# Graph message passing with edge MLP, aggregation and layer-normalised node update

A Trainium2 kernel in raw Bass, and a series of changes to it. Each change is traced through the code, then its result is given.

`edge_path` walks 403 units of 512 edges. The sync queue loads edge attributes, gpsimd gathers node rows into `hx`, the tensor engine runs both edge layers, and scalar and vector split activations into high and low parts. Seven units form a window that one-hot matmuls sum in bank 6 or 7; the window is then copied out, transposed back into that bank and added into `aggT` by `window_add`. After most windows a node tile runs in the same bank through `up`, `norm`, `turn`, `down` and `finish`, and sync stores it to `out`. Explicit semaphores order all engines, and a flag selects a general path when destinations do not fit the windows.

## The inputs

The reference program's inputs, by name, type and shape:

~~~text
x: float32 [6250, 256]
src: int32 [206250]
dst: int32 [206250]
edge_attr_65: float32 [206250, 65]
L0_gnn_W_e1: float32 [256, 64]
L0_gnn_b_e1: float32 [256]
L0_gnn_W_e2: float32 [256, 256]
L0_gnn_b_e2: float32 [256]
L0_gnn_W_le: float32 [256, 256]
L0_gnn_b_le: float32 [256]
L0_gnn_W_g1: float32 [256, 256]
L0_gnn_b_g1: float32 [256]
L0_gnn_ln_g: float32 [256]
L0_gnn_ln_b: float32 [256]
L0_gnn_W_g2: float32 [256, 256]
L0_gnn_b_g2: float32 [256]
~~~

## The kernel

This version passes the check below. Parts that the changes do not touch are left out, as marked.

~~~python
import concourse.bass as bass
from concourse import mybir
from contextlib import ExitStack
F32 = mybir.dt.float32
F32R = mybir.dt.float32r
I32 = mybir.dt.int32
ALU = mybir.AluOpType
ACT = mybir.ActivationFunctionType
AX = mybir.AxisListType
N = 6250
E = 206250
D = 256
F = 64
EPS = 1e-05
P = 128
NT = 49
NP = NT * P
LAST = N - (NT - 1) * P
ST = 125
NS = E // ST
TILES = (E + P - 1) // P
FULL = E // P
TAIL = E - FULL * P
UNITS = TILES // 4
GU = 7
GROUPS = (UNITS + GU - 1) // GU
GE = GU * 4 * P
TOP = NP - P
NR = 3
NX = 4
NW = 1
NM = 4
FUSE = 7
SPLIT = 9
EDGES = 1
LATE = 8
FIRST = 8
ASIDE = 4
COUNT = 12
OWN = 9
HOLD = 2
NXT = 3
TILE_AFTER = {g: 6 * ((g - 3) // GU) + (g - 3) % GU for g in range(3, GROUPS) if (g - 3) % GU < GU - 1}
NEED = 8
NODE_GROUPS = [(4 * g, min(4, NT - 4 * g)) for g in range((NT + 3) // 4)]
def gnn(nc, x, src, dst, src_m, dst_m, pol_m, pol, first, attrT, W_e1T, b_e1, b_e1r, W_e2, b_e2, W_leT, b_le,
        W_g1T, b_g1, ln_g, ln_b, W_g2T, b_g2, out):
    ctx = ExitStack()
    with ctx:
        tables = nc.dram_tensor("gather_table", [NP, D], F32, kind="Internal").ap()
        aggd = nc.dram_tensor("aggregate_table", [NP + P, D], F32, kind="Internal").ap()
        def sb(name, shape, dt=F32, c=ctx):
            return c.enter_context(nc.sbuf_tensor(name, shape, dt))
        def sem(name, c=ctx):
            return c.enter_context(nc.semaphore(name))
        bank = [ctx.enter_context(nc.psum_tensor(f"bank{i}", [P, 512], F32)) for i in range(8)]
# ... lines 57 to 85 left out
        def setup(c):
# ... lines 87 to 127 left out
            def weights(eng):
                for dst_ap, src_ap in loads:
                    eng.dma_start(dst_ap, src_ap).then_inc(s_w, 16)
            def indices(eng):
                eng.wait_ge(s_z, 3)
                for dst_ap, src_ap in edges:
                    eng.dma_start(dst_ap, src_ap).then_inc(s_i, 16)
            def gpsimd(eng):
                eng.memset(dst_i[:, FULL:TILES], 2 * NP).then_inc(s_z, 1)
                eng.memset(sidx[:, FULL:TILES], 0).then_inc(s_z, 1)
                eng.memset(gt[:, FULL:TILES], 0.0).then_inc(s_z, 1)
                eng.memset(ones[:, :], 1.0).then_inc(s_m, 1)
                eng.memset(onr[:, :].bitcast(F32), 1.0).then_inc(s_m, 1)
                eng.memset(c2r[:, :].bitcast(F32), 0.0).then_inc(s_m, 1)
                eng.memset(g1r[:, :].bitcast(F32), 0.0).then_inc(s_m, 1)
                eng.memset(g2r[:, :].bitcast(F32), 0.0).then_inc(s_m, 1)
                eng.memset(w1r[:, 1, :].bitcast(F32), 0.0).then_inc(s_m, 1)
                eng.iota(iota_i[:, :], pattern=[[1, P]], base=0, channel_multiplier=0).then_inc(s_io, 1)
# ... lines 146 to 149 left out
            def fuse(eng):
                eng.wait_ge(s_w, 16 * len(loads))
                for k in range(2):
                    for m in range(2):
# ... lines 154 to 159 left out
            def count_bad(eng):
                eng.wait_ge(s_bad, 1)
                eng.wait_ge(s_m, 6)
                eng.matmul(bank[6][0:1, D:D + 1], bad[:, 0:1], ones[:, 0:1], start=True, stop=True).then_inc(s_f, 1)
            n = [0]
            def link(eng, ins):
                n[0] += 1
                ins.then_inc(s_v, 1)
                eng.wait_ge(s_v, n[0])
            def vector(eng):
                eng.wait_ge(s_io, 2)
                eng.tensor_copy(iota[:, :], iota_i[:, :])
                yield
                eng.wait_ge(s_w, 16 * len(loads))
                eng.wait_ge(s_m, 6)
                eng.tensor_copy(w1r[0:F, 0, :], w1[0:F, :])
# ... lines 176 to 180 left out
                eng.tensor_tensor(w1r[32:33, 1, :], btmp[32:33, :], btmr[32:33, :].bitcast(F32),
                                  ALU.subtract).then_inc(s_wt, 1)
                yield
                eng.wait_ge(s_c, 1)
# ... lines 185 to 190 left out
                eng.tensor_tensor(wcr[:, 1, :, :], wc[:, :, :], wcr[:, 0, :, :].bitcast(F32),
                                  ALU.subtract).then_inc(s_wt, 1)
                yield
            def slots_and_gates(eng):
                w = 4 * GU
                m = FULL // w
                sv = slot[:, 0:m * w].rearrange("p (g k) -> p g k", k=w)
                bv = base[:, 0:m].rearrange("p (g k) -> p g k", k=1).broadcast_to([P, m, w])
                eng.wait_ge(s_i, 16 * len(edges))
                eng.tensor_copy(base[:, :], first_i[:, :])
                link(eng, eng.tensor_copy(slot[:, :], dst_i[:, :]))
# ... lines 202 to 211 left out
                yield
            def aside(eng):
                eng.memset(low2[:, :], 0.0)
                eng.tensor_copy(need[:, 3:GROUPS], need_i[:, :, :].rearrange("p a b -> p (a b)")[:, 0:GROUPS - 3])
                yield
                link(eng, eng.tensor_copy(g1r[0:1, :], bg1[:, :]))
                eng.tensor_tensor(g1r[32:33, :], bg1[:, :], g1r[0:1, :].bitcast(F32), ALU.subtract)
                yield
                link(eng, eng.tensor_copy(g2r[0:1, :], bg2[:, :]))
                eng.tensor_tensor(g2r[32:33, :], bg2[:, :], g2r[0:1, :].bitcast(F32), ALU.subtract).then_inc(s_gb, 1)
                yield
                eng.tensor_reduce(low2[:, 0:1], slot[:, 0:FULL], axis=AX.X, op=ALU.max)
# ... lines 224 to 229 left out
                eng.tensor_copy(low2[0:TAIL, 2:3], slot[0:TAIL, FULL:TILES])
                link(eng, eng.tensor_copy(low2[0:TAIL, 3:4], slot[0:TAIL, FULL:TILES]))
                yield
                link(eng, eng.tensor_scalar(low2[:, 0:4:2], low2[:, 0:4:2], 0.0, None, ALU.is_gt))
                eng.tensor_scalar(low2[:, 4:5], low2[:, 4:5], 0.0, None, ALU.is_lt)
                link(eng, eng.tensor_scalar(low2[:, 1:4:2], low2[:, 1:4:2], float(1 - P), None, ALU.is_lt))
                eng.tensor_reduce(bad[:, 0:1], low2[:, :], axis=AX.X, op=ALU.max).then_inc(s_bad, 1)
                yield
            def flag(eng):
                eng.wait_ge(s_f, 1)
                eng.tensor_copy(flag_i[:, :], bank[6][0:1, D:D + 1]).then_inc(s_fl, 1)
            return {"weights": weights, "indices": indices, "gpsimd": gpsimd, "fuse": fuse, "count_bad": count_bad,
                    "vector": vector, "edges": slots_and_gates, "aside": aside, "flag": flag, "s_i": s_i, "n_i": 16 * len(edges), "s_w": s_w,
                    "n_w": 16 * len(loads)}
        s_x = [sem(f"s_x{i}") for i in range(len(NODE_GROUPS))]
        def nodes(c, tag, s_o1, s_o, again, cx):
            h = sb(f"h{tag}", [P, 2, 4, D], F32, c)
            nb = sb(f"nb{tag}", [P, NT], F32, c)
            x_sb = sb(f"x_sb{tag}", [P, NT, D], F32, cx)
            G = len(NODE_GROUPS)
            s_z = sem(f"s_z{tag}", c)
            s_bl = sem(f"s_bl{tag}", c)
            s_st = sem(f"s_st{tag}", c)
            s_ag = sem(f"s_ag{tag}", c)
            s_sq = sem(f"s_sq{tag}", c)
# ... lines 255 to 261 left out
            def loads(eng):
                for g, (t, n) in enumerate(NODE_GROUPS[:-1]):
                    eng.dma_start(x_sb[:, t:t + n, :],
                                  x[t * P:(t + n) * P, :].rearrange("(t p) d -> p t d", p=P)).then_inc(s_x[g], 16)
                    if g == 0:
                        eng.dma_start(ble[:, :], b_le[None, :].broadcast_to([P, D])).then_inc(s_bl, 16)
                eng.wait_ge(s_z, 1)
                eng.dma_start(x_sb[0:LAST, NT - 1, :], x[(NT - 1) * P:N, :]).then_inc(s_x[-1], 16)
            def stores(eng):
                for g, (t, n) in enumerate(NODE_GROUPS):
# ... lines 272 to 274 left out
                    yield g
            def vector(eng):
                eng.memset(x_sb[96:P, NT - 1, :], 0.0).then_inc(s_z, 1)
                def finish_group(g):
# ... lines 279 to 375 left out
        def part(u):
            return raw[:, (u // 2) % NR, 512 * (u % 2):512 * (u % 2) + 512]
        def loaded(eng, u):
            eng.wait_ge(r_load[(u // 2) % NR], 32 * ((u // 2) // NR + 1))
        def load_raw(eng, n):
            w = min(1024, E - 1024 * n)
            for r in (0, F):
                eng.dma_start(raw[r:r + F, n % NR, 0:w], attrT[1:1 + F, 1024 * n:1024 * n + w]).then_inc(r_load[n % NR], 16)
# ... lines 384 to 388 left out
        def raw_low(eng, u):
            loaded(eng, u)
            eng.wait_ge(r_rh, u + 1)
            eng.tensor_tensor(rlo[F:P, u % NM, :], part(u)[F:P], rhi[F:P, u % NM, :].bitcast(F32),
                              ALU.subtract).then_inc(r_rl, 1)
        def nodes_again():
            with ExitStack() as c:
                s_ob = sem("s_ob", c)
                b = nodes(c, "b", s_ob, s_ob, 1, c)
                block = c.enter_context(nc.Block())
                @block.sync
                def _(eng):
                    eng.wait_ge(n_o, 16 * NT)
                    b["loads"](eng)
                    for _ in b["stores"](eng):
                        pass
                    eng.wait_ge(s_ob, 16 * len(NODE_GROUPS))
                @block.scalar
                def _(eng):
                    for _ in b["scalar"](eng):
                        pass
                @block.gpsimd
                def _(eng):
                    for _ in b["gpsimd"](eng):
                        pass
                @block.tensor
                def _(eng):
                    for _ in b["tensor"](eng):
                        pass
                @block.vector
                def _(eng):
                    eng.wait_ge(n_o, 16 * NT)
                    for _ in b["vector"](eng):
                        pass
        def edge_path():
            with ExitStack() as c:
                a = setup(c)
                mhl = sb("mhl", [P, 2, 4, 2, D], F32R, c)
                mh = mhl[:, :, :, 0, :]
                ml = mhl[:, :, :, 1, :]
                with ExitStack() as cx:
                    b = nodes(c, "a", s_o1, s_oa, 0, cx)
                hh = sb("hh", [P, 2, 2, 512], F32R, c)
                hl = sb("hl", [P, 2, 2, 512], F32R, c)
# ... lines 433 to 436 left out
                hn = sb("hn", [P, 2, D], F32, c)
                rt = sb("rt", [P, 2, 2, P], F32, c)
                hx = sb("hx", [P, NX, 4, D], F32, c)
                away = b["h"][:, 1, :, :].rearrange("p (a b) (c d) -> p a (b c) d", a=2, c=2)
# ... lines 441 to 450 left out
                r_sg = sem("r_sg", c)
                r_ev = sem("r_ev", c)
                n_x = [sem(f"n_x{i}", c) for i in range(NXT)]
                n_up = sem("n_up", c)
                n_st = sem("n_st", c)
                n_ag = sem("n_ag", c)
                n_sq = sem("n_sq", c)
                n_rs = sem("n_rs", c)
                n_hn = sem("n_hn", c)
                n_tu = sem("n_tu", c)
                n_rt = sem("n_rt", c)
                n_dn = sem("n_dn", c)
                n_y = sem("n_y", c)
                r_tr = sem("r_tr", c)
                r_ad = sem("r_ad", c)
                LA = [bank[0], bank[1]]
                LB = [bank[2], bank[3], bank[4], bank[5]]
                SG = [bank[6], bank[7]]
                def after(t):
                    return min(GU * (t // 6) + t % 6 + 3, GROUPS - 1)
                def home(t):
                    return LA[0] if t == NT - 1 else SG[after(t) % 2]
                def rows(t):
                    return LAST if t == NT - 1 else P
                def seeds(u):
                    return u - 1 + u // 2
                block = c.enter_context(nc.Block())
                @block.sync
                def _(eng):
                    def x_load(t):
                        if t >= NXT:
                            eng.wait_ge(n_o, 16 * (t - NXT + 1))
                        eng.dma_start(xt[0:rows(t), t % NXT, :], x[t * P:t * P + rows(t), :]).then_inc(n_x[t % NXT], 16)
                    def store(t):
                        eng.wait_ge(n_y, t + 1)
                        eng.dma_start(out[t * P:t * P + rows(t), :], xt[0:rows(t), t % NXT, :]).then_inc(n_o, 16)
                    b["loads"](eng)
                    a["weights"](eng)
                    load_raw(eng, 0)
                    for g in b["stores"](eng):
                        if g == EDGES:
                            a["indices"](eng)
                        if g == LATE:
                            load_raw(eng, 1)
                    load_raw(eng, 2)
                    eng.dma_start(wg1[:, :, :], W_g1T.rearrange("(k p) n -> p k n", p=P)).then_inc(s_wg, 16)
                    eng.dma_start(wg2[:, :, :], W_g2T.rearrange("(k p) n -> p k n", p=P)).then_inc(s_wg, 16)
                    eng.wait_ge(s_o1, 16 * FIRST)
                    for t in range(NXT):
                        x_load(t)
                    place = {(GU * g + 23) // 2: t for g, t in TILE_AFTER.items()}
                    done = 0
                    for n in range(NR, (UNITS + 1) // 2):
                        eng.wait_ge(r_rl, 2 * (n - NR) + 2)
                        load_raw(eng, n)
                        if n in place:
                            done = place[n] + 1
                            if done >= 2:
                                x_load(done + 1)
                            store(done - 1)
                    for t in range(done, NT):
                        if t >= 1 and t + 2 < NT:
                            x_load(t + 2)
                        store(t)
                @block.gpsimd
                def _(eng):
                    a["gpsimd"](eng)
                    for _ in b["gpsimd"](eng):
                        pass
                    eng.wait_ge(a["s_i"], a["n_i"])
                    eng.wait_ge(s_o1, 16 * FIRST)
                    eng.wait_ge(s_oa, 16 * (len(NODE_GROUPS) - FIRST))
                    for u in range(UNITS):
                        if u >= NX and u % NW == 0:
                            eng.wait_ge(r_t, 2 * (u + NW - 1 - NX) + 2)
                        for j in range(4):
                            t = 4 * u + j
                            eng.indirect_dma_start(out=hx[:, u % NX, j, :], out_offset=None, in_=tables,
                                                   in_offset=bass.IndirectOffsetOnAxis(ap=sidx[:, t:t + 1], axis=0)
                                                   ).then_inc(r_hx[t % (4 * NX)], 16)
                @block.scalar
                def _(eng):
# ... lines 533 to 538 left out
                    def seed(u):
                        eng.wait_ge(r_ml, 2 * (u - 2) + 2)
                        for q in range(u % 2, 2):
                            eng.copy(LB[(2 * u + q) % 4][:, :].rearrange("p (j n) -> p j n", j=2),
                                     c2[:, :].rearrange("p (a n) -> p a n", a=1).broadcast_to([P, 2, D])).then_inc(r_sd, 1)
                    def message_high(u, q):
                        if u >= 2:
# ... lines 546 to 563 left out
                    def window_out(g):
                        eng.wait_ge(r_sg, min(GU * g + GU, UNITS))
                        if g >= 2:
                            eng.wait_ge(r_tr, g - 1)
                        eng.copy(agw[:, g % 2, :], SG[g % 2][:, 0:D]).then_inc(r_ev, 1)
                    def root(t):
                        eng.wait_ge(n_ag, t + 1)
                        eng.activation(rs[:, t:t + 1], mv[:, t:t + 1, 1], ACT.Sqrt, bias=eps[:, 0:1]).then_inc(n_sq, 1)
                    def lift(t):
                        eng.wait_ge(n_tu, t + 1)
                        if t == 0:
                            eng.wait_ge(a["s_w"], a["n_w"])
                        if t >= 2:
                            eng.wait_ge(n_dn, t - 1)
# ... lines 578 to 589 left out
                    eng.wait_ge(s_sl, 1)
                    eng.wait_ge(b["s_hb"], len(NODE_GROUPS) - 1)
                    onehot(0)
                    onehot_end(0)
                    raw_high(eng, 2)
                    eng.wait_ge(s_wt, 2)
                    for u in range(UNITS):
                        if u + 1 < UNITS:
# ... lines 598 to 623 left out
                def _(eng):
                    def hidden_low(u):
                        if u >= 2:
                            eng.wait_ge(r_l2, 2 * (u - 2) + 2)
                        for k in range(2):
                            eng.wait_ge(r_hh, 2 * u + k + 1)
                            eng.scalar_tensor_tensor(out=hl[:, u % 2, k, :], in0=LA[k][:, :], scalar=0.0,
                                                     in1=hh[:, u % 2, k, :].bitcast(F32),
                                                     op0=ALU.max, op1=ALU.subtract).then_inc(r_hl, 1)
                    def total(u, q):
                        eng.wait_ge(r_l2, 2 * u + q + 1)
                        for j in range(2):
                            t = 4 * u + 2 * q + j
                            eng.wait_ge(r_hx[t % (4 * NX)], 16 * (t // (4 * NX) + 1))
                            b = LB[(2 * u + q) % 4][:, D * j:D * j + D]
                            last = eng.scalar_tensor_tensor(out=b, in0=b, scalar=gt[:, t:t + 1],
                                                            in1=hx[:, u % NX, 2 * q + j, :],
                                                            op0=ALU.mult, op1=ALU.add)
                        last.then_inc(r_t, 1)
                    def message_low(u):
                        if u >= 2:
                            eng.wait_ge(r_sg, u - 1)
                        for q in range(2):
                            eng.wait_ge(r_mh, 2 * u + q + 1)
                            eng.scalar_tensor_tensor(out=ml[:, u % 2, 2 * q:2 * q + 2, :],
                                                     in0=LB[(2 * u + q) % 4][:, :].rearrange("p (j n) -> p j n", j=2),
                                                     scalar=0.0,
                                                     in1=mh[:, u % 2, 2 * q:2 * q + 2, :].bitcast(F32),
                                                     op0=ALU.max, op1=ALU.subtract).then_inc(r_ml, 1)
                    def window_add(g):
                        b0 = eng.value_load(base_i[0:1, g:g + 1], min_val=0, max_val=TOP)
                        eng.wait_ge(r_tr, g + 1)
                        if g == 0:
                            eng.wait_ge(b["s_e"], len(NODE_GROUPS))
                        if g >= 1:
                            eng.wait_ge(r_ad, g)
                        to = aggT[:, :, bass.ds(b0, P)]
                        eng.tensor_tensor(to, to, SG[g % 2][:, D:D + 2 * P].rearrange("p (k n) -> p k n", k=2),
                                          ALU.add).then_inc(r_ad, 1)
                    def stats(t):
                        eng.wait_ge(n_up, t + 1)
                        eng.bn_stats(st[:, t, :], home(t)[:, 0:D]).then_inc(n_st, 1)
                    def moments(t):
                        eng.wait_ge(n_st, t + 1)
                        eng.bn_aggr(mv[:, t, :], st[:, t, :]).then_inc(n_ag, 1)
                    def invert(t):
                        eng.wait_ge(n_sq, t + 1)
                        eng.reciprocal(rs[:, t:t + 1], rs[:, t:t + 1]).then_inc(n_rs, 1)
                    def norm(t):
                        eng.wait_ge(n_rs, t + 1)
                        if t >= 2:
                            eng.wait_ge(n_tu, t - 1)
                        eng.tensor_scalar(hn[:, t % 2, :], home(t)[:, 0:D], mv[:, t, 0:1], rs[:, t:t + 1],
                                          ALU.subtract, ALU.mult).then_inc(n_hn, 1)
                    def finish(t):
                        eng.wait_ge(n_dn, t + 1)
                        eng.wait_ge(n_x[t % NXT], 16 * (t // NXT + 1))
                        r = rows(t)
                        eng.tensor_tensor(xt[0:r, t % NXT, :], home(t)[0:r, 0:D], xt[0:r, t % NXT, :],
                                          ALU.add).then_inc(n_y, 1)
                    eng.memset(rlo[0:F, :, :].bitcast(F32), 1.0).then_inc(r_one, 1)
                    own = a["vector"](eng)
                    for step in b["vector"](eng):
                        if OWN <= step < OWN + 3:
                            next(own)
                    for _ in own:
                        pass
                    raw_low(eng, 0)
                    raw_low(eng, 1)
                    own = a["edges"](eng)
                    next(own)
                    next(own)
                    aside = a["aside"](eng)
                    hidden_low(0)
                    for _ in own:
                        pass
                    raw_low(eng, 2)
                    for u in range(UNITS):
                        t = TILE_AFTER.get(u // GU - 1)
                        if u + 1 < UNITS:
                            hidden_low(u + 1)
                        if u % GU == 4 and t is not None:
                            stats(t)
                        if u % GU == 5 and t is not None:
                            norm(t)
                        total(u, 0)
                        if u % GU == 4 and t is not None:
                            moments(t)
                        total(u, 1)
                        if u % GU == 0 and u // GU - 2 in TILE_AFTER:
                            finish(TILE_AFTER[u // GU - 2])
                        if u + 3 < UNITS:
                            raw_low(eng, u + 3)
                        message_low(u)
                        if u % GU == 4 and t is not None:
                            invert(t)
                        if u % GU == 1 and u >= GU:
                            window_add(u // GU - 1)
                        if u >= ASIDE:
                            next(aside, None)
                        if u == COUNT + 1:
                            a["flag"](eng)
                    stats(NT - 3)
                    moments(NT - 3)
                    window_add(GROUPS - 1)
                    invert(NT - 3)
                    norm(NT - 3)
                    for t in (NT - 2, NT - 1):
                        stats(t)
                        moments(t)
                    for t in (NT - 2, NT - 1):
                        invert(t)
                        norm(t)
                    finish(NT - 3)
                    finish(NT - 2)
                    finish(NT - 1)
                @block.tensor
                def _(eng):
                    c2w = c2r[:, :].rearrange("p (a n) -> p a n", a=1).broadcast_to([P, 2, D])
                    def first_layer(u):
                        eng.wait_ge(r_rl, u + 1)
                        if u == 0:
                            eng.wait_ge(r_one, 1)
                            eng.wait_ge(s_wt, 1)
                        for k in range(2):
                            if u >= 1:
                                eng.wait_ge(r_hl, 2 * (u - 1) + k + 1)
                            eng.matmul(LA[k][:, :], w1r[:, 0, k * P:k * P + P], rhi[:, u % NM, :], start=True, stop=False)
                            eng.matmul(LA[k][:, :], w1r[:, 1, k * P:k * P + P], rlo[:, u % NM, :],
                                       start=False, stop=True).then_inc(r_l1, 1)
                    def second_layer(u):
                        eng.wait_ge(r_hh, 2 * u + 2)
                        eng.wait_ge(r_hl, 2 * u + 2)
                        if u == 0:
                            eng.wait_ge(s_wt, 2)
                        if u == 1:
                            eng.wait_ge(b["s_e"], len(NODE_GROUPS))
                        for q in range(2):
                            seeded = u >= 2 and (q == 1 or u % 2 == 0)
                            if seeded:
                                eng.wait_ge(r_sd, seeds(u) - 1 + q)
# ... lines 765 to 779 left out
                    def segment(u):
                        g = u // GU
                        eng.wait_ge(r_ml, 2 * u + 2)
                        eng.wait_ge(r_oh, u + 1)
                        if u % GU == 0 and g - 2 in TILE_AFTER:
                            eng.wait_ge(n_y, TILE_AFTER[g - 2] + 1)
                        elif u % GU == 0 and g >= 2:
                            eng.wait_ge(r_ad, g - 1)
                        if u == 2 * GU:
                            eng.wait_ge(s_fl, 1)
                        ends = u % GU == GU - 1 or u == UNITS - 1
                        for j in range(4):
                            for i in range(2):
                                last = eng.matmul(SG[g % 2][:, 0:D], oh[:, u % 3, j, :], mhl[:, u % 2, j, i, :],
                                                  start=(u % GU == 0 and j == 0 and i == 0), stop=(ends and j == 3 and i == 1))
                        last.then_inc(r_sg, 1)
                    def window_turn(g):
                        eng.wait_ge(r_ev, g + 1)
                        for k in range(2):
                            last = eng.transpose(SG[g % 2][:, D + k * P:D + k * P + P], agw[:, g % 2, k * P:k * P + P], ident[:, :])
                        last.then_inc(r_tr, 1)
                    def up(t, k):
                        if k == 0:
                            if t == 0:
                                eng.wait_ge(s_wg, 32)
                                eng.wait_ge(s_gb, 1)
                            eng.wait_ge(r_ad, after(t) + 1)
                            eng.matmul(home(t)[:, 0:D], onr[:, :], g1r[:, :], start=True, stop=False)
                        last = eng.matmul(home(t)[:, 0:D], aggT[:, k, t * P:t * P + P], wg1[:, k, :], start=False, stop=(k == 1))
                        if k == 1:
                            last.then_inc(n_up, 1)
                    def turn(t):
                        eng.wait_ge(n_hn, t + 1)
                        for k in range(2):
                            last = eng.transpose(home(t)[:, D + k * P:D + k * P + P], hn[:, t % 2, k * P:k * P + P], ident[:, :])
                        last.then_inc(n_tu, 1)
                    def down(t, k):
                        if k == 0:
                            eng.wait_ge(n_rt, t + 1)
                            eng.matmul(home(t)[:, 0:D], onr[:, :], g2r[:, :], start=True, stop=False)
                        last = eng.matmul(home(t)[:, 0:D], rt[:, t % 2, k, :], wg2[:, k, :], start=False, stop=(k == 1))
                        if k == 1:
                            last.then_inc(n_dn, 1)
                    for g in b["tensor"](eng):
                        if g == FUSE:
                            a["fuse"](eng)
                    first_layer(0)
                    for u in range(UNITS):
                        t = TILE_AFTER.get(u // GU - 1)
                        if u + 1 < UNITS:
                            first_layer(u + 1)
                        if u % GU == 0 and u // GU - 2 in TILE_AFTER:
                            down(TILE_AFTER[u // GU - 2], 1)
                        second_layer(u)
                        if u >= 1:
                            segment(u - 1)
                        if u % GU == 1 and u >= GU:
                            window_turn(u // GU - 1)
                        if u % GU == 2 and t is not None:
                            up(t, 0)
                        if u % GU == 3 and t is not None:
                            up(t, 1)
                        if u % GU == 5 and t is not None:
                            turn(t)
                        if u % GU == 6 and t is not None:
                            down(t, 0)
                        if u == COUNT:
                            a["count_bad"](eng)
                    segment(UNITS - 1)
                    window_turn(GROUPS - 1)
                    turn(NT - 3)
                    for t in (NT - 2, NT - 1):
                        up(t, 0)
# ... lines 853 to 860 left out
        def general_path(tag):
            with ExitStack() as c:
# ... lines 863 to 890 left out
                with nc.Block() as block:
                    @block.vector
                    def _(eng):
                        eng.memset(zz[:, :, :], 0.0).then_inc(s0, 1)
                        eng.wait_ge(s2, 1)
                        eng.tensor_copy(tr[:, :], tr_i[:, :])
                    @block.gpsimd
                    def _(eng):
                        eng.memset(low[:, :], 1.0).then_inc(s1, 1)
                        eng.iota(tr_i[:, :], pattern=[[0, 1]], base=NP, channel_multiplier=1).then_inc(s2, 1)
                        eng.wait_ge(s1, 1)
                        eng.affine_select(out=low[:, :], in_=low[:, :], compare_op=ALU.is_gt, fill=0.0,
                                          base=0, pattern=[[-1, P]], channel_multiplier=1)
                    @block.sync
                    def _(eng):
                        eng.wait_ge(s0, 1)
                        for t in range(0, NT + 1, 2):
                            eng.dma_start(aggd[t * P:(t + 2) * P, :].rearrange("(t p) d -> p t d", p=P),
                                          zz[:, :, :]).then_inc(s3, 16)
                        eng.wait_ge(s3, 16 * len(range(0, NT + 1, 2)))
                sl = sem(f"s_l{tag}", c)
                sg = sem(f"s_ga{tag}", c)
# ... lines 913 to 921 left out
                with nc.Fori(0, NS) as i:
                    with nc.Block() as block:
                        @block.sync
                        def _(eng):
                            for s in every:
                                eng.sem_clear(s)
                        @block.gpsimd
                        def _(eng):
                            eng.dma_reset(range(sg.num, sg.num + 1))
                            eng.dma_reset(range(s_sc.num, s_sc.num + 1))
                            eng.sem_clear(sg)
                            eng.sem_clear(s_sc)
                    with nc.Block() as block:
                        @block.sync
                        def _(eng):
                            e0 = i * ST
                            eng.dma_start(raw[:, :], attrT[1:1 + F, bass.ds(e0, ST)]).then_inc(sl, 16)
                            eng.dma_start(pl[:, :], pol[bass.ds(e0, ST)][:, None]).then_inc(sl, 16)
                            eng.dma_start(si[:, :], src[bass.ds(e0, ST)][:, None]).then_inc(sl, 16)
                            eng.dma_start(di[:, :], dst[bass.ds(e0, ST)][:, None]).then_inc(sl, 16)
                            eng.dma_start(dbi[:, :], dst[bass.ds(e0, ST)][None, :].broadcast_to([ST, ST])).then_inc(sl, 16)
                        @block.gpsimd
                        def _(eng):
                            eng.wait_ge(sl, 80)
                            eng.indirect_dma_start(out=hx[:, :], out_offset=None, in_=tables,
                                                   in_offset=bass.IndirectOffsetOnAxis(ap=si[:, 0:1], axis=0)).then_inc(sg, 16)
                            eng.wait_ge(s_ss, 1)
                            eng.indirect_dma_start(out=aggd,
                                                   out_offset=bass.IndirectOffsetOnAxis(ap=ti[:, 0:1], axis=0),
                                                   in_=ssum[:, :], in_offset=None, compute_op=ALU.add).then_inc(s_sc, 16)
                            eng.wait_ge(s_sc, 16)
                        @block.tensor
                        def _(eng):
                            eng.wait_ge(sl, 80)
                            for k in range(2):
                                last = eng.matmul(bank[k][:, 0:ST], w1[0:F, k * P:k * P + P], raw[:, :], start=True, stop=True)
                            last.then_inc(s_l1, 1)
                            eng.wait_ge(s_hid, 1)
                            for k in range(2):
                                eng.matmul(bank[2][0:ST, 0:D], hid[:, k, :], wc[:, k, :], start=(k == 0), stop=False)
                            eng.matmul(bank[2][0:ST, 0:D], ones[0:1, 0:ST], c2[0:1, :], start=False, stop=True).then_inc(s_l2, 1)
                            eng.wait_ge(s_ms, 1)
                            eng.matmul(bank[3][0:ST, 0:D], eq[:, :], msr[:, :], start=True, stop=True).then_inc(s_sum, 1)
                        @block.scalar
                        def _(eng):
                            eng.wait_ge(s_l1, 1)
                            for k in range(2):
                                last = eng.activation(hid[:, k, :], bank[k][:, 0:ST], ACT.Relu, bias=b1[:, k:k + 1])
                            last.then_inc(s_hid, 1)
# ... lines 971 to 1002 left out
                    def _(eng):
                        for t in range(NT):
                            if t >= 2:
                                eng.wait_ge(s_at, t - 1)
                            eng.dma_start(ag[:, t % 2, :], aggd[t * P:(t + 1) * P, :]).then_inc(s_al[t % 2], 16)
                    @block.tensor
                    def _(eng):
                        for t in range(NT):
                            eng.wait_ge(s_al[t % 2], 16 * (t // 2 + 1))
                            if t >= 2:
                                eng.wait_ge(s_ad, t - 1)
                            for k in range(2):
                                last = eng.transpose(bank[t % 2][:, k * P:k * P + P], ag[:, t % 2, k * P:k * P + P], ident[:, :])
                            last.then_inc(s_at, 1)
                    @block.vector
                    def _(eng):
                        for t in range(NT):
                            eng.wait_ge(s_at, t + 1)
                            to = aggT[:, :, t * P:(t + 1) * P]
                            eng.tensor_tensor(to, bank[t % 2][:, 0:2 * P].rearrange("p (k n) -> p k n", k=2), to,
                                              ALU.add).then_inc(s_ad, 1)
        def node_update():
            with ExitStack() as c:
# ... lines 1026 to 1043 left out
                def _(eng):
                    for t in range(NT):
                        r = rows(t)
                        if t >= 1:
                            eng.wait_ge(u_o, 16 * t)
                        eng.dma_start(xt[0:r, :], x[t * P:t * P + r, :]).then_inc(u_x, 16)
                        eng.wait_ge(u_y, t + 1)
                        eng.dma_start(out[t * P:t * P + r, :], xt[0:r, :]).then_inc(u_o, 16)
                    eng.wait_ge(u_o, 16 * NT)
                @block.tensor
                def _(eng):
                    for t in range(NT):
# ... lines 1056 to 1059 left out
                        eng.matmul(bank[0][:, 0:D], aggT[:, 1, t * P:t * P + P], wg1[:, 1, :], start=False,
                                   stop=True).then_inc(u_up, 1)
                        eng.wait_ge(u_hn, t + 1)
                        if t >= 1:
# ... lines 1064 to 1071 left out
                        eng.matmul(bank[2][:, 0:D], rt[:, 0, :], wg2[:, 0, :], start=False, stop=False)
                        eng.matmul(bank[2][:, 0:D], rt[:, 1, :], wg2[:, 1, :], start=False, stop=True).then_inc(u_dn, 1)
                @block.scalar
                def _(eng):
                    for t in range(NT):
                        eng.wait_ge(u_ag, t + 1)
                        eng.activation(rs[:, t:t + 1], mv[:, t:t + 1, 1], ACT.Sqrt, bias=eps[:, 0:1]).then_inc(u_sq, 1)
                        eng.wait_ge(u_tu, t + 1)
                        if t >= 1:
                            eng.wait_ge(u_dn, t)
                        for k in range(2):
                            last = eng.activation(rt[:, k, :], bank[1][:, k * P:k * P + P], ACT.Relu,
                                                  bias=lnb[:, k:k + 1], scale=lng[:, k:k + 1])
                        last.then_inc(u_rt, 1)
                @block.vector
                def _(eng):
                    for t in range(NT):
                        r = rows(t)
                        eng.wait_ge(u_up, t + 1)
                        eng.bn_stats(st[:, t, :], bank[0][:, 0:D]).then_inc(u_v, 1)
                        eng.wait_ge(u_v, 2 * t + 1)
                        eng.bn_aggr(mv[:, t, :], st[:, t, :]).then_inc(u_ag, 1)
                        eng.wait_ge(u_sq, t + 1)
                        eng.reciprocal(rs[:, t:t + 1], rs[:, t:t + 1]).then_inc(u_v, 1)
                        eng.wait_ge(u_v, 2 * t + 2)
                        if t >= 1:
                            eng.wait_ge(u_tu, t)
                        eng.tensor_scalar(hn[:, :], bank[0][:, 0:D], mv[:, t, 0:1], rs[:, t:t + 1],
                                          ALU.subtract, ALU.mult).then_inc(u_hn, 1)
                        eng.wait_ge(u_dn, t + 1)
                        eng.wait_ge(u_x, 16 * (t + 1))
                        eng.tensor_tensor(xt[0:r, :], bank[2][0:r, 0:D], xt[0:r, :], ALU.add).then_inc(u_y, 1)
        def stored():
            with nc.Block() as block:
                @block.sync
                def _(eng):
                    eng.wait_ge(n_o, 16 * NT)
        with early:
            edge_path()
        crowded = nc.values_load(flag_i[0:1, 0:1], min_val=0, max_val=P)
        with nc.If(crowded > 0):
            nodes_again()
            general_path("b")
            node_update()
        stored()
def kernel(**inputs):
    import numpy as _np
    import concourse.bacc as _bacc
    from concourse import mybir as _mybir
    from concourse.bass_utils import run_bass_kernel_spmd as _run
    w = {k: _np.asarray(v) for k, v in inputs.items()}
    p = "L0_gnn_"
    data = [
        ("x", w["x"]), ("src", w["src"]), ("dst", w["dst"]),
        ("src_m", w["src"][:FULL * P].reshape(FULL, P).T), ("dst_m", w["dst"][:FULL * P].reshape(FULL, P).T),
        ("pol_m", w["edge_attr_65"][:FULL * P, 0].reshape(FULL, P).T), ("pol", w["edge_attr_65"][:, 0]),
        ("first", w["dst"][::GE]),
# ... lines 1129 to 1131 left out
        ("W_leT", _np.ascontiguousarray(w[p + "W_le"].T)), ("b_le", w[p + "b_le"]),
        ("W_g1T", _np.ascontiguousarray(w[p + "W_g1"].T)), ("b_g1", w[p + "b_g1"]),
        ("ln_g", w[p + "ln_g"].reshape(2, P).T), ("ln_b", w[p + "ln_b"].reshape(2, P).T),
        ("W_g2T", _np.ascontiguousarray(w[p + "W_g2"].T)), ("b_g2", w[p + "b_g2"]),
    ]
    nc = _bacc.Bacc("TRN2", target_bir_lowering=False, num_devices=1)
    arrays, args = {}, []
    for name, a in data:
        a = _np.ascontiguousarray(a)
        arrays[f"in_{name}"] = a
        args.append(nc.dram_tensor(f"in_{name}", a.shape, _mybir.dt.from_np(a.dtype), kind="ExternalInput").ap())
    o = nc.dram_tensor("out_0", (N, D), _mybir.dt.float32, kind="ExternalOutput").ap()
# ... lines 1144 to 1147 left out
~~~

## The check

Each version is built for the chip and then run in the instruction-level simulator with its race detector on. The run must end, and the outputs must be finite and agree with the reference within bounds. A version can fail by a data race (a PSUM bank conflict among them), a semaphore race, a deadlock, NaN or inf, wrong values, a read of memory that it has not written, or a refusal by the build. The simulator fills memory that was never written with NaN and refuses most reads of bytes that still belong to an earlier tile.

## Change 1, to the kernel above

~~~diff
--- before.py
+++ after.py
@@ -398,7 +398,6 @@
                 block = c.enter_context(nc.Block())
                 @block.sync
                 def _(eng):
-                    eng.wait_ge(n_o, 16 * NT)
                     b["loads"](eng)
                     for _ in b["stores"](eng):
                         pass
@@ -417,7 +416,6 @@
                         pass
                 @block.vector
                 def _(eng):
-                    eng.wait_ge(n_o, 16 * NT)
                     for _ in b["vector"](eng):
                         pass
         def edge_path():
@@ -1110,10 +1108,10 @@
             edge_path()
         crowded = nc.values_load(flag_i[0:1, 0:1], min_val=0, max_val=P)
         with nc.If(crowded > 0):
+            stored()
             nodes_again()
             general_path("b")
             node_update()
-        stored()
 def kernel(**inputs):
     import numpy as _np
     import concourse.bacc as _bacc
~~~

The change drops the `n_o` waits at the head of the sync and vector streams in `nodes_again`, and moves the call of `stored()` from after `nc.If(crowded > 0)` to its first line. Two things are to be checked: whether the `n_o` wait in `stored()` precedes every reuse of buffers in `nodes_again`, and whether all DMAs into `out` are awaited before the kernel ends on both outcomes of the `If`.

`stored()` holds one sync instruction, `eng.wait_ge(n_o, 16 * NT)`. As the first line under `nc.If(crowded > 0)` it stands ahead of the whole `nodes_again` block, where the sync loads fill `x_sb` and the vector clears `x_sb[96:P, NT - 1, :]`. On the taken outcome the stores that read `xt` have landed before those buffers are rewritten, so the first place holds.

`edge_path` issues NT = 49 stores, and each adds 16 to `n_o`. Its waits on that semaphore are those in `x_load`, `eng.wait_ge(n_o, 16 * (t - NXT + 1))`. The last load is t = 48 with NXT = 3, so the highest count awaited is 16 × 46 = 736. The stores of tiles 46, 47 and 48 are issued after that wait.

When `crowded` is 0 the body of the `If` is skipped, and `stored()` with it. No engine waits on `n_o` again. The program ends on that outcome with three DMAs into `out` that nothing has awaited.

Verdict: it fails with a semaphore race.

Result: the version failed with a semaphore race.

~~~text
SemaphoreRace: The program ends on core 0 but no engine of the core is ordered after these semaphore increments. Wait for each on core 0 before the program ends (a plain Pool drain also waits for Pool's own DMAs):
  semaphore $127 n_o: SP (I-907) (incremented it to 752), SP (I-909) (incremented it to 768), SP (I-911) (incremented it to 784)
~~~

## Change 2, to the kernel above

~~~diff
--- before.py
+++ after.py
@@ -239,7 +239,7 @@
                 eng.wait_ge(s_f, 1)
                 eng.tensor_copy(flag_i[:, :], bank[6][0:1, D:D + 1]).then_inc(s_fl, 1)
             return {"weights": weights, "indices": indices, "gpsimd": gpsimd, "fuse": fuse, "count_bad": count_bad,
-                    "vector": vector, "edges": slots_and_gates, "aside": aside, "flag": flag, "s_i": s_i, "n_i": 16 * len(edges), "s_w": s_w,
+                    "vector": vector, "edges": slots_and_gates, "aside": aside, "flag": flag, "s_i": s_i, "n_i": 16 * len(edges), "s_w": s_w, "btmp": btmp,
                     "n_w": 16 * len(loads)}
         s_x = [sem(f"s_x{i}") for i in range(len(NODE_GROUPS))]
         def nodes(c, tag, s_o1, s_o, again, cx):
@@ -460,6 +460,8 @@
                 n_tu = sem("n_tu", c)
                 n_rt = sem("n_rt", c)
                 n_dn = sem("n_dn", c)
+                n_s1 = sem("n_s1", c)
+                n_s2 = sem("n_s2", c)
                 n_y = sem("n_y", c)
                 r_tr = sem("r_tr", c)
                 r_ad = sem("r_ad", c)
@@ -717,7 +719,7 @@
                         message_low(u)
                         if u % GU == 4 and t is not None:
                             invert(t)
-                        if u % GU == 1 and u >= GU:
+                        if u % GU == 2 and u >= GU:
                             window_add(u // GU - 1)
                         if u >= ASIDE:
                             next(aside, None)
@@ -835,9 +837,8 @@
                             segment(u - 1)
                         if u % GU == 1 and u >= GU:
                             window_turn(u // GU - 1)
-                        if u % GU == 2 and t is not None:
+                        if u % GU == 3 and t is not None:
                             up(t, 0)
-                        if u % GU == 3 and t is not None:
                             up(t, 1)
                         if u % GU == 5 and t is not None:
                             turn(t)
~~~

The change runs `window_add` one unit later, issues `up(t, 0)` and `up(t, 1)` together at `u % GU == 3`, creates unused semaphores `n_s1` and `n_s2`, and returns `btmp` from `setup`. Two things are to be checked: whether every wait on `r_ad` in `up` and `segment` can be met without a cycle between engines, and whether the shortened last group still reaches the moved `window_add` and `up` calls.

For window g, `window_turn(g)` runs in tensor unit 7(g+1)+1, `window_add(g)` now in vector unit u = 7(g+1)+2, and `up`, which waits `r_ad, after(t) + 1`, in tensor unit u+1. Up to `window_add` the vector waits on `r_hh` for u+1, `r_l2` and `r_mh` for u, `r_sg` up to u-1 and `r_tr`, besides `r_load`, `r_rh`, `r_hx`, its own `r_ad` and, for window 0, `b["s_e"]`. The tensor work behind these stands ahead of that `up`. Before `up` the tensor needs `hidden_low(u + 1)` and `message_low(u)`, both ahead of `window_add` on the vector. No circle forms.

`segment(7g)` runs in tensor unit 7g+1. Where it waits `r_ad, g - 1`, the matching `window_add(g - 2)` sits in vector unit 7g-5. Where it waits `n_y`, `finish` sits in vector unit 7g, ahead of the `message_low(7g)` that `segment` needs anyway.

403 units are 57 × 7 + 4, so the last group has residues 0 to 3. Unit 401 issues `window_add(56)`, making `r_ad` 57, which is `after(46) + 1`. Unit 402 issues both `up` calls for tile 46, and the tail's `stats(NT - 3)` gets its 47th `n_up`. The new semaphores and the `btmp` key are used nowhere.

Verdict: it passes the check.

Result: the version passed the check.

## Change 3, to the kernel above

~~~diff
--- before.py
+++ after.py
@@ -398,7 +398,6 @@
                 block = c.enter_context(nc.Block())
                 @block.sync
                 def _(eng):
-                    eng.wait_ge(n_o, 16 * NT)
                     b["loads"](eng)
                     for _ in b["stores"](eng):
                         pass
@@ -417,7 +416,6 @@
                         pass
                 @block.vector
                 def _(eng):
-                    eng.wait_ge(n_o, 16 * NT)
                     for _ in b["vector"](eng):
                         pass
         def edge_path():
@@ -1110,6 +1108,7 @@
             edge_path()
         crowded = nc.values_load(flag_i[0:1, 0:1], min_val=0, max_val=P)
         with nc.If(crowded > 0):
+            stored()
             nodes_again()
             general_path("b")
             node_update()
~~~

The change drops the `n_o` waits from the sync and vector streams of `nodes_again` and calls `stored()` first inside `nc.If(crowded > 0)`, keeping the later call. Two things are to be checked: whether the block in `stored()` holds every engine of `nodes_again` until `n_o` reaches `16 * NT`, and whether `n_o` still holds that count at the second `stored()` on both outcomes of the `If`.

The 49 stores read `xt` and raise `n_o` by 16 each. `x_load` awaits 16 × 46 = 736 at most, so three stores can be in flight when `edge_path` ends. In `nodes_again` the sync loads and the vector memset write `x_sb`. `stored()` now stands before that block, and its sync wait asks for the full `16 * NT`. The kernel relies on a block's end joining its engines: in the `nc.Fori` of `general_path` sync clears the semaphores in `every` in one block, and the tensor stream of the next block opens with `eng.wait_ge(sl, 80)`, which the count left by the pass before would meet if that stream were not held for the clear. The vector therefore enters `nodes_again` behind the full count, as does every other engine.

`wait_ge` compares and takes nothing away. `nodes_again` passes `s_ob` for its stores, and `node_update` counts its stores into `out` on `u_o`. The diff adds no increment or clear of `n_o`; the version it starts from also waits for the same count in `nodes_again` and again after the `If`. On the skipped outcome the final `stored()` collects the last three stores itself. Both outcomes end with every store awaited.

Verdict: it passes the check.

Result: the version passed the check.

## Change 4, on top of change 2

~~~diff
--- before.py
+++ after.py
@@ -497,6 +497,9 @@
                     load_raw(eng, 2)
                     eng.dma_start(wg1[:, :, :], W_g1T.rearrange("(k p) n -> p k n", p=P)).then_inc(s_wg, 16)
                     eng.dma_start(wg2[:, :, :], W_g2T.rearrange("(k p) n -> p k n", p=P)).then_inc(s_wg, 16)
+                    eng.wait_ge(s_wt, 1)
+                    eng.dma_start(ble[:, :], b_g1[None, :].broadcast_to([P, D])).then_inc(s_wg, 16)
+                    eng.dma_start(a["btmp"][:, :], b_g2[None, :].broadcast_to([P, D])).then_inc(s_wg, 16)
                     eng.wait_ge(s_o1, 16 * FIRST)
                     for t in range(NXT):
                         x_load(t)
@@ -677,6 +680,13 @@
                             eng.wait_ge(n_tu, t - 1)
                         eng.tensor_scalar(hn[:, t % 2, :], home(t)[:, 0:D], mv[:, t, 0:1], rs[:, t:t + 1],
                                           ALU.subtract, ALU.mult).then_inc(n_hn, 1)
+                    def seed_up(t):
+                        if t == 0:
+                            eng.wait_ge(s_wg, 64)
+                        eng.wait_ge(r_ev, after(t) + 1)
+                        eng.tensor_copy(home(t)[:, 0:D], ble[:, :]).then_inc(n_s1, 1)
+                    def seed_down(t):
+                        eng.tensor_copy(home(t)[:, 0:D], a["btmp"][:, :]).then_inc(n_s2, 1)
                     def finish(t):
                         eng.wait_ge(n_dn, t + 1)
                         eng.wait_ge(n_x[t % NXT], 16 * (t // NXT + 1))
@@ -704,6 +714,8 @@
                         t = TILE_AFTER.get(u // GU - 1)
                         if u + 1 < UNITS:
                             hidden_low(u + 1)
+                        if u % GU == 2 and t is not None:
+                            seed_up(t)
                         if u % GU == 4 and t is not None:
                             stats(t)
                         if u % GU == 5 and t is not None:
@@ -717,9 +729,11 @@
                         if u + 3 < UNITS:
                             raw_low(eng, u + 3)
                         message_low(u)
+                        if u % GU == 5 and t is not None:
+                            seed_down(t)
                         if u % GU == 4 and t is not None:
                             invert(t)
-                        if u % GU == 2 and u >= GU:
+                        if u % GU == 1 and u >= GU:
                             window_add(u // GU - 1)
                         if u >= ASIDE:
                             next(aside, None)
@@ -727,15 +741,19 @@
                             a["flag"](eng)
                     stats(NT - 3)
                     moments(NT - 3)
+                    seed_up(NT - 2)
+                    seed_up(NT - 1)
                     window_add(GROUPS - 1)
                     invert(NT - 3)
                     norm(NT - 3)
+                    seed_down(NT - 3)
                     for t in (NT - 2, NT - 1):
                         stats(t)
                         moments(t)
                     for t in (NT - 2, NT - 1):
                         invert(t)
                         norm(t)
+                        seed_down(t)
                     finish(NT - 3)
                     finish(NT - 2)
                     finish(NT - 1)
@@ -803,11 +821,11 @@
                     def up(t, k):
                         if k == 0:
                             if t == 0:
-                                eng.wait_ge(s_wg, 32)
-                                eng.wait_ge(s_gb, 1)
+                                eng.wait_ge(s_wg, 64)
                             eng.wait_ge(r_ad, after(t) + 1)
-                            eng.matmul(home(t)[:, 0:D], onr[:, :], g1r[:, :], start=True, stop=False)
-                        last = eng.matmul(home(t)[:, 0:D], aggT[:, k, t * P:t * P + P], wg1[:, k, :], start=False, stop=(k == 1))
+                            eng.wait_ge(n_s1, t + 1)
+                        last = eng.matmul(home(t)[:, 0:D], aggT[:, k, t * P:t * P + P], wg1[:, k, :], start=False, stop=(k == 1),
+                                          skip_group_check=True)
                         if k == 1:
                             last.then_inc(n_up, 1)
                     def turn(t):
@@ -818,8 +836,9 @@
                     def down(t, k):
                         if k == 0:
                             eng.wait_ge(n_rt, t + 1)
-                            eng.matmul(home(t)[:, 0:D], onr[:, :], g2r[:, :], start=True, stop=False)
-                        last = eng.matmul(home(t)[:, 0:D], rt[:, t % 2, k, :], wg2[:, k, :], start=False, stop=(k == 1))
+                            eng.wait_ge(n_s2, t + 1)
+                        last = eng.matmul(home(t)[:, 0:D], rt[:, t % 2, k, :], wg2[:, k, :], start=False, stop=(k == 1),
+                                          skip_group_check=True)
                         if k == 1:
                             last.then_inc(n_dn, 1)
                     for g in b["tensor"](eng):
@@ -837,8 +856,9 @@
                             segment(u - 1)
                         if u % GU == 1 and u >= GU:
                             window_turn(u // GU - 1)
+                        if u % GU == 2 and t is not None:
+                            up(t, 0)
                         if u % GU == 3 and t is not None:
-                            up(t, 0)
                             up(t, 1)
                         if u % GU == 5 and t is not None:
                             turn(t)
~~~

The change replaces the bias matmuls of `up` and `down` with vector copies, `seed_up` and `seed_down`, restores the earlier slots, and places `seed_down` after `message_low`. Two things are to be checked: whether the written-bits of `home(t)[:, 0:D]` are set when the `start=False` matmuls accumulate, and whether `seed_down` is ordered against `norm`'s read of `home(t)` and `turn`'s transposes into that bank.

`segment` sets the bits of columns 0 to 255 of `SG[g % 2]`; then `window_turn` transposes into columns 256 to 511. `eng.transpose` must start its own group, since `general_path` rewrites `bank[t % 2]` by transposes alone. The Trainium skill's page "PSUM — Partial Sum Buffer" states that a starting write clears the whole bank's bits on the quadrants it writes, that vector writes set none, and that two engines on one bank and quadrant collide whatever the columns. So in banks 6 and 7 `up` overwrites its seed and a nonzero `b_g1` is lost there, which only the comparison after the run sees.

`after(0)` is 3, so `home(0)` is bank 7. In unit 33 the vector issues `norm(0)`, both `total` calls, `raw_low`, `message_low(33)` and `seed_down(0)`. `n_hn` releases `turn(0)`, which the tensor issues behind `second_layer(33)` and `segment(32)`.

The vector's waits after `norm(0)` in that stretch name `r_l2` up to 68, `r_hx`, `r_load`, `r_rh`, `r_sg` up to 32 and `r_mh`. None names `n_tu`, and `seed_down` has no wait. Its copy into columns 0 to 255 and `turn`'s transposes into columns 256 to 511 of bank 7 are unordered, and they collide during the run.

Verdict: it fails with a data race.

Result: the version failed with a data race.

~~~text
PsumBankConflict: PSUM bank conflict (core 0): DVE WRITE(bank7) and the earlier PE WRITE(bank7) both use PSUM bank 7, partitions 0-31, and nothing orders them: the earlier instruction is PE instruction #1357 and engine DVE is only synchronized with PE instructions through #1347. Two engines may not access one 2048-byte PSUM bank within the same 32-partition quadrant at the same time, reads included and whether or not their bytes overlap (here partitions 0-127 on PE and 0-127 on DVE): the bank is one single-ported RAM per partition and the hardware does not arbitrate. On trn2 the NEFF runs to completion and NRT reports TRAINIUM_NC_ERROR_TYPE_PSUM_COLLISION (NRT_EXEC_COMPLETED_WITH_ERR, code 1004), a colliding read can return corrupted data and a colliding Activation or DVE write is mostly dropped; measured for every pairing of a PE write, an Activation read or write and a DVE read or write in one block, clean across quadrants and across banks. Order the two with a semaphore wait, or put them on different banks. (neuron-cc's scheduler fences such pairs, in a pass concourse does not run; Tile serializes the accesses to each PSUM bank.)
[cut]
~~~

## Change 5, on top of change 2

~~~diff
--- before.py
+++ after.py
@@ -497,6 +497,9 @@
                     load_raw(eng, 2)
                     eng.dma_start(wg1[:, :, :], W_g1T.rearrange("(k p) n -> p k n", p=P)).then_inc(s_wg, 16)
                     eng.dma_start(wg2[:, :, :], W_g2T.rearrange("(k p) n -> p k n", p=P)).then_inc(s_wg, 16)
+                    eng.wait_ge(s_wt, 1)
+                    eng.dma_start(ble[:, :], b_g1[None, :].broadcast_to([P, D])).then_inc(s_wg, 16)
+                    eng.dma_start(a["btmp"][:, :], b_g2[None, :].broadcast_to([P, D])).then_inc(s_wg, 16)
                     eng.wait_ge(s_o1, 16 * FIRST)
                     for t in range(NXT):
                         x_load(t)
@@ -677,6 +680,13 @@
                             eng.wait_ge(n_tu, t - 1)
                         eng.tensor_scalar(hn[:, t % 2, :], home(t)[:, 0:D], mv[:, t, 0:1], rs[:, t:t + 1],
                                           ALU.subtract, ALU.mult).then_inc(n_hn, 1)
+                    def seed_up(t):
+                        if t == 0:
+                            eng.wait_ge(s_wg, 64)
+                        eng.wait_ge(r_ev, after(t) + 1)
+                        eng.tensor_copy(home(t)[:, 0:D], ble[:, :]).then_inc(n_s1, 1)
+                    def seed_down(t):
+                        eng.tensor_copy(home(t)[:, 0:D], a["btmp"][:, :]).then_inc(n_s2, 1)
                     def finish(t):
                         eng.wait_ge(n_dn, t + 1)
                         eng.wait_ge(n_x[t % NXT], 16 * (t // NXT + 1))
@@ -704,10 +714,13 @@
                         t = TILE_AFTER.get(u // GU - 1)
                         if u + 1 < UNITS:
                             hidden_low(u + 1)
+                        if u % GU == 2 and t is not None:
+                            seed_up(t)
                         if u % GU == 4 and t is not None:
                             stats(t)
                         if u % GU == 5 and t is not None:
                             norm(t)
+                            seed_down(t)
                         total(u, 0)
                         if u % GU == 4 and t is not None:
                             moments(t)
@@ -719,7 +732,7 @@
                         message_low(u)
                         if u % GU == 4 and t is not None:
                             invert(t)
-                        if u % GU == 2 and u >= GU:
+                        if u % GU == 1 and u >= GU:
                             window_add(u // GU - 1)
                         if u >= ASIDE:
                             next(aside, None)
@@ -727,15 +740,19 @@
                             a["flag"](eng)
                     stats(NT - 3)
                     moments(NT - 3)
+                    seed_up(NT - 2)
+                    seed_up(NT - 1)
                     window_add(GROUPS - 1)
                     invert(NT - 3)
                     norm(NT - 3)
+                    seed_down(NT - 3)
                     for t in (NT - 2, NT - 1):
                         stats(t)
                         moments(t)
                     for t in (NT - 2, NT - 1):
                         invert(t)
                         norm(t)
+                        seed_down(t)
                     finish(NT - 3)
                     finish(NT - 2)
                     finish(NT - 1)
@@ -803,23 +820,23 @@
                     def up(t, k):
                         if k == 0:
                             if t == 0:
-                                eng.wait_ge(s_wg, 32)
-                                eng.wait_ge(s_gb, 1)
+                                eng.wait_ge(s_wg, 64)
                             eng.wait_ge(r_ad, after(t) + 1)
-                            eng.matmul(home(t)[:, 0:D], onr[:, :], g1r[:, :], start=True, stop=False)
-                        last = eng.matmul(home(t)[:, 0:D], aggT[:, k, t * P:t * P + P], wg1[:, k, :], start=False, stop=(k == 1))
+                            eng.wait_ge(n_s1, t + 1)
+                        last = eng.matmul(home(t)[:, 0:D], aggT[:, k, t * P:t * P + P], wg1[:, k, :], start=False, stop=(k == 1),
+                                          skip_group_check=True)
                         if k == 1:
                             last.then_inc(n_up, 1)
                     def turn(t):
-                        eng.wait_ge(n_hn, t + 1)
+                        eng.wait_ge(n_s2, t + 1)
                         for k in range(2):
                             last = eng.transpose(home(t)[:, D + k * P:D + k * P + P], hn[:, t % 2, k * P:k * P + P], ident[:, :])
                         last.then_inc(n_tu, 1)
                     def down(t, k):
                         if k == 0:
                             eng.wait_ge(n_rt, t + 1)
-                            eng.matmul(home(t)[:, 0:D], onr[:, :], g2r[:, :], start=True, stop=False)
-                        last = eng.matmul(home(t)[:, 0:D], rt[:, t % 2, k, :], wg2[:, k, :], start=False, stop=(k == 1))
+                        last = eng.matmul(home(t)[:, 0:D], rt[:, t % 2, k, :], wg2[:, k, :], start=False, stop=(k == 1),
+                                          skip_group_check=True)
                         if k == 1:
                             last.then_inc(n_dn, 1)
                     for g in b["tensor"](eng):
@@ -837,8 +854,9 @@
                             segment(u - 1)
                         if u % GU == 1 and u >= GU:
                             window_turn(u // GU - 1)
+                        if u % GU == 2 and t is not None:
+                            up(t, 0)
                         if u % GU == 3 and t is not None:
-                            up(t, 0)
                             up(t, 1)
                         if u % GU == 5 and t is not None:
                             turn(t)
~~~

The change seeds `up` and `down` by vector copies instead of bias matmuls, issues `seed_down` straight after `norm`, and makes `turn` wait on `n_s2` instead of `n_hn`. Two things are to be checked: whether `n_s2` guarantees that `norm` has finished reading `home(t)` and writing `hn`, and whether the written-bits of `home(t)[:, 0:D]` are set when the `start=False` matmuls accumulate.

`norm(t)` reads `home(t)[:, 0:D]`, writes `hn` and increments `n_hn`. The next vector call is `seed_down(t)`, which copies `btmp` over the same `home(t)[:, 0:D]` and increments `n_s2`. No wait stands between them, and `turn` no longer waits on `n_hn`. The Trainium skill's page "VectorE: DVE Perf Modes" states that the drain after an op is no data fence, that a held instruction starts only when every earlier Vector instruction has finished, and that a next op that is not held starts earlier. These operands all start at partition 0, so the copy is not held.

The first case is t = 0 in unit 33, where `after(0)` = 3 makes `home(0)` bank 7. The copy's write of bank 7 is unordered behind `norm`'s read of the same columns. Nothing orders the copy itself behind `norm`: a data race.

At the second place, `general_path` rewrites `bank[t % 2]` by transposes alone, so each `eng.transpose` starts a group and clears its bank's bits. `window_turn` and `turn` thus leave columns 0 to 255 clear, and in banks 6 and 7 the `start=False` matmuls overwrite both seeds. Nonzero biases are lost there, but values are compared only after the run.

Verdict: it fails with a data race.

Result: the version failed with a data race.

~~~text
RaceCondition: Single-core race (core 0)
WRITE(bank7) without proper synchronization with prior op READ(bank7) which is DVE instruction #477, but this WRITE is only synchronized with DVE instructions through #474.
Prior Instruction I-17800 : DVE TensorScalarPtr wait:S[n_rs]>=1 out=[dt.float32@hn_set:[[512, 128], [1, 256]]] in=[dt.float32@bank7_set:[[512, 128], [1, 256]], dt.float32@mv_set:[[98, 128], [1, 1]], dt.float32@rs_set:[[49, 128], [1, 1]]] op0=AluOpType.subtract reverse0=False op1=AluOpType.mult reverse1=False apply_transpose=False is_tensor_scalar_addr=False is_scalar_tensor_tensor=False is_tensor_tensor_scan=False negate_second_output=False  update:S[n_hn]++1
Current Instruction I-17801 : DVE TensorCopy out=[dt.float32@bank7_set:[[512, 128], [1, 256]]] in=[dt.float32@btmp_set:[[256, 128], [1, 256]]]  update:S[n_s2]++1
~~~

## Change 6, on top of change 2

~~~diff
--- before.py
+++ after.py
@@ -497,6 +497,9 @@
                     load_raw(eng, 2)
                     eng.dma_start(wg1[:, :, :], W_g1T.rearrange("(k p) n -> p k n", p=P)).then_inc(s_wg, 16)
                     eng.dma_start(wg2[:, :, :], W_g2T.rearrange("(k p) n -> p k n", p=P)).then_inc(s_wg, 16)
+                    eng.wait_ge(s_wt, 1)
+                    eng.dma_start(ble[:, :], b_g1[None, :].broadcast_to([P, D])).then_inc(s_wg, 16)
+                    eng.dma_start(a["btmp"][:, :], b_g2[None, :].broadcast_to([P, D])).then_inc(s_wg, 16)
                     eng.wait_ge(s_o1, 16 * FIRST)
                     for t in range(NXT):
                         x_load(t)
@@ -677,6 +680,14 @@
                             eng.wait_ge(n_tu, t - 1)
                         eng.tensor_scalar(hn[:, t % 2, :], home(t)[:, 0:D], mv[:, t, 0:1], rs[:, t:t + 1],
                                           ALU.subtract, ALU.mult).then_inc(n_hn, 1)
+                    def seed_up(t):
+                        if t == 0:
+                            eng.wait_ge(s_wg, 64)
+                        eng.wait_ge(r_ev, after(t) + 1)
+                        eng.tensor_copy(home(t)[:, 0:D], ble[:, :]).then_inc(n_s1, 1)
+                    def seed_down(t):
+                        eng.wait_ge(n_hn, t + 1)
+                        eng.tensor_copy(home(t)[:, 0:D], a["btmp"][:, :]).then_inc(n_s2, 1)
                     def finish(t):
                         eng.wait_ge(n_dn, t + 1)
                         eng.wait_ge(n_x[t % NXT], 16 * (t // NXT + 1))
@@ -704,6 +715,8 @@
                         t = TILE_AFTER.get(u // GU - 1)
                         if u + 1 < UNITS:
                             hidden_low(u + 1)
+                        if u % GU == 2 and t is not None:
+                            seed_up(t)
                         if u % GU == 4 and t is not None:
                             stats(t)
                         if u % GU == 5 and t is not None:
@@ -711,6 +724,8 @@
                         total(u, 0)
                         if u % GU == 4 and t is not None:
                             moments(t)
+                        if u % GU == 5 and t is not None:
+                            seed_down(t)
                         total(u, 1)
                         if u % GU == 0 and u // GU - 2 in TILE_AFTER:
                             finish(TILE_AFTER[u // GU - 2])
@@ -719,7 +734,7 @@
                         message_low(u)
                         if u % GU == 4 and t is not None:
                             invert(t)
-                        if u % GU == 2 and u >= GU:
+                        if u % GU == 1 and u >= GU:
                             window_add(u // GU - 1)
                         if u >= ASIDE:
                             next(aside, None)
@@ -727,15 +742,19 @@
                             a["flag"](eng)
                     stats(NT - 3)
                     moments(NT - 3)
+                    seed_up(NT - 2)
+                    seed_up(NT - 1)
                     window_add(GROUPS - 1)
                     invert(NT - 3)
                     norm(NT - 3)
+                    seed_down(NT - 3)
                     for t in (NT - 2, NT - 1):
                         stats(t)
                         moments(t)
                     for t in (NT - 2, NT - 1):
                         invert(t)
                         norm(t)
+                        seed_down(t)
                     finish(NT - 3)
                     finish(NT - 2)
                     finish(NT - 1)
@@ -803,23 +822,23 @@
                     def up(t, k):
                         if k == 0:
                             if t == 0:
-                                eng.wait_ge(s_wg, 32)
-                                eng.wait_ge(s_gb, 1)
+                                eng.wait_ge(s_wg, 64)
                             eng.wait_ge(r_ad, after(t) + 1)
-                            eng.matmul(home(t)[:, 0:D], onr[:, :], g1r[:, :], start=True, stop=False)
-                        last = eng.matmul(home(t)[:, 0:D], aggT[:, k, t * P:t * P + P], wg1[:, k, :], start=False, stop=(k == 1))
+                            eng.wait_ge(n_s1, t + 1)
+                        last = eng.matmul(home(t)[:, 0:D], aggT[:, k, t * P:t * P + P], wg1[:, k, :], start=False, stop=(k == 1),
+                                          skip_group_check=True)
                         if k == 1:
                             last.then_inc(n_up, 1)
                     def turn(t):
-                        eng.wait_ge(n_hn, t + 1)
+                        eng.wait_ge(n_s2, t + 1)
                         for k in range(2):
                             last = eng.transpose(home(t)[:, D + k * P:D + k * P + P], hn[:, t % 2, k * P:k * P + P], ident[:, :])
                         last.then_inc(n_tu, 1)
                     def down(t, k):
                         if k == 0:
                             eng.wait_ge(n_rt, t + 1)
-                            eng.matmul(home(t)[:, 0:D], onr[:, :], g2r[:, :], start=True, stop=False)
-                        last = eng.matmul(home(t)[:, 0:D], rt[:, t % 2, k, :], wg2[:, k, :], start=False, stop=(k == 1))
+                        last = eng.matmul(home(t)[:, 0:D], rt[:, t % 2, k, :], wg2[:, k, :], start=False, stop=(k == 1),
+                                          skip_group_check=True)
                         if k == 1:
                             last.then_inc(n_dn, 1)
                     for g in b["tensor"](eng):
@@ -837,8 +856,9 @@
                             segment(u - 1)
                         if u % GU == 1 and u >= GU:
                             window_turn(u // GU - 1)
+                        if u % GU == 2 and t is not None:
+                            up(t, 0)
                         if u % GU == 3 and t is not None:
-                            up(t, 0)
                             up(t, 1)
                         if u % GU == 5 and t is not None:
                             turn(t)
~~~

The change seeds `up` and `down` by vector copies from refilled `ble` and `btmp`; `seed_down` waits on `n_hn` between the two `total` calls, and `turn` waits on `n_s2`. Two things are to be checked: whether all earlier readers of `ble` and `btmp` have finished when their new DMAs start, and whether the written-bits of `home(t)[:, 0:D]` are set when the `start=False` matmuls accumulate.

The printed reader of `btmp` is the subtraction into `w1r[32:33, 1, :]`, which increments `s_wt`. Sync waits `s_wt, 1` before both refills, behind its `b["stores"](eng)` loop over the 13 node groups. No printed reader is left behind.

`general_path` rewrites `bank[t % 2]` by transposes alone, so `eng.transpose` starts its own group. `window_turn` therefore clears the bits of columns 0 to 255 in its bank, 6 or 7, `up` overwrites its seed there, and a nonzero `b_g1` is lost; values are compared only after the run.

The tail breaks during the run. `after(47)` is 57, so `home(47)` is `SG[1]`, bank 7. In the loop, `window_add(g)` has waited `r_tr, g + 1` one unit before `seed_up`. In the tail `seed_up(NT - 2)` precedes `window_add(GROUPS - 1)` and waits only for `r_ev` at 58. `window_turn(57)` waits for that same count. Once `window_out(57)` releases both, the vector writes columns 0 to 255 of bank 7 and the tensor columns 256 to 511, with no order between them. The Trainium skill's page "PSUM — Partial Sum Buffer" counts this as a collision whatever the columns.

Verdict: it fails with a data race.

Result: the version failed with a data race.

~~~text
PsumBankConflict: PSUM bank conflict (core 0): PE WRITE(bank7) and the earlier DVE WRITE(bank7) both use PSUM bank 7, partitions 0-31, and nothing orders them: the earlier instruction is DVE instruction #4174 and engine PE is only synchronized with DVE instructions through #4173. Two engines may not access one 2048-byte PSUM bank within the same 32-partition quadrant at the same time, reads included and whether or not their bytes overlap (here partitions 0-127 on DVE and 0-127 on PE): the bank is one single-ported RAM per partition and the hardware does not arbitrate. On trn2 the NEFF runs to completion and NRT reports TRAINIUM_NC_ERROR_TYPE_PSUM_COLLISION (NRT_EXEC_COMPLETED_WITH_ERR, code 1004), a colliding read can return corrupted data and a colliding Activation or DVE write is mostly dropped; measured for every pairing of a PE write, an Activation read or write and a DVE read or write in one block, clean across quadrants and across banks. Order the two with a semaphore wait, or put them on different banks. (neuron-cc's scheduler fences such pairs, in a pass concourse does not run; Tile serializes the accesses to each PSUM bank.)
[cut]
~~~
